# A change to a kernel

A Trainium2 kernel in raw Bass. Each change is traced through the code before it is run; then its result is given, and at the end why.

## The inputs

From the reference program:

~~~python
kernel_name = 'mk_rec_standalone_d1_rec_r8_9c35a6'
_drawn_inputs = setup_inputs
def setup_inputs(seed: int=0):
    np.random.seed(seed)
    _w = jnp.asarray
    def _rec_inputs():
        import jax
        import jax.numpy as jnp
        _rk = jax.random.key(seed)
        r_goods = -6.35064e-05 + 0.99983 * jax.random.normal(jax.random.fold_in(_rk, 1), (2048, 200, 32), jnp.float32)
        r_candidate_ad = -0.00499425 + 1.0058 * jax.random.normal(jax.random.fold_in(_rk, 2), (2048, 32), jnp.float32)
        return (r_goods, r_candidate_ad)
    r_goods, r_candidate_ad = _rec_inputs()
    def _L0_rec_setup():
        import jax, jax.numpy as jnp
        import numpy as np
        B, N, K = (1024, 200, 32)
        HID = 36
        IN_DIM = K * (K + 2)
        key = jax.random.key(seed)
        ks = jax.random.split(key, 4)
        candidate_ad = jax.random.normal(ks[0], (B, K), dtype=jnp.float32)
        goods = jax.random.normal(ks[1], (B, N, K), dtype=jnp.float32)
        W1 = jax.random.normal(ks[2], (IN_DIM, HID), dtype=jnp.float32) * (1.0 / np.sqrt(IN_DIM))
        b1 = jnp.zeros((HID,), dtype=jnp.float32)
        W2 = jax.random.normal(ks[3], (HID, 1), dtype=jnp.float32) * (1.0 / np.sqrt(HID))
        b2 = jnp.zeros((1,), dtype=jnp.float32)
        return {'candidate_ad': candidate_ad, 'goods': goods, 'W1': W1, 'b1': b1, 'W2': W2, 'b2': b2}
    _L0_rec_all = _L0_rec_setup()
    _L0_rec_in = {k: v for k, v in _L0_rec_all.items() if k in ('W1', 'b1', 'W2', 'b2')}
    del _L0_rec_all
    return {'r_goods': r_goods, 'r_candidate_ad': r_candidate_ad, 'L0_rec_W1': _L0_rec_in['W1'], 'L0_rec_b1': _L0_rec_in['b1'], 'L0_rec_W2': _L0_rec_in['W2'], 'L0_rec_b2': _L0_rec_in['b2']}
def setup_inputs(seed=0):
    import zlib
    import numpy as np
    out = dict(_drawn_inputs(seed))
    spreads = {'L0_rec_b1': (0.0, 0.352)}
    factors = {}
    for name, (base, spread) in spreads.items():
        noise = np.random.default_rng([zlib.crc32(name.encode()), seed]).standard_normal(out[name].shape)
        drawn = base * np.exp(spread * noise) if base else spread * noise
        out[name] = jnp.asarray(drawn.astype(out[name].dtype))
    for name, factor in factors.items():
        out[name] = (out[name] * factor).astype(out[name].dtype)
    return out
~~~

## The kernel

This version passes the check below.

~~~python
from contextlib import ExitStack
import concourse.bass as bass
from concourse import mybir
F32 = mybir.dt.float32
BF16 = mybir.dt.bfloat16
ALU = mybir.AluOpType
ACT = mybir.ActivationFunctionType
P = 128
B, N, K, H = 2048, 200, 32, 36
Q = 4
HALF_H = H // 2
ROWS = 3 * H + HALF_H
DUO_B = 7
U = 4
DUOS = 294
UNITS = 2 * DUOS
TILES = UNITS // U
BLOCK = 4
COL_TILES = 4
DUOS_C = BLOCK * U // 2 // COL_TILES
SLOTS = 16
TURNS = TILES // SLOTS
REST = TILES - TURNS * SLOTS
TURN_BLOCKS = SLOTS // BLOCK
BLOCKS = TURNS * TURN_BLOCKS
ACT_SLOTS = 8
BD_SLOTS = 4
SUM_LAG = 2
LAG = 10
PARTS = 3
CUT_AT = BLOCK + 2
MOVE_AT = 12
WIDE = 1
WIDE_SLOTS = 2 * BLOCK
WIDEN_AT = (0, 1, 2, 3)
LOAD = 1
STORE = 8
W1_CHUNKS = 6
BANK = 512
C_QMASK = 0
C_B1 = C_QMASK + Q
C_B2 = C_B1 + 2
C_W1B = C_B2 + 1
C_W1A = C_W1B + H
C_W2 = C_W1A + 2 * P
C_ALL = C_W2 + DUOS_C * 2 * 32
def build(nc, goods_t, cand_t, w1_outer, small, spread, out_t):
    with ExitStack() as ctx:
        def sb(name, shape, dt=F32):
            return ctx.enter_context(nc.sbuf_tensor(name, shape, dt))
        def ps(name, shape):
            return ctx.enter_context(nc.psum_tensor(name, shape, F32))
        def sem(name):
            return ctx.enter_context(nc.semaphore(name))
        goods = sb("goods", [P, SLOTS, U, N])
        act = sb("act", [P, ACT_SLOTS, U, N])
        wb = sb("wb", [P, H, DUOS, 2])
        bd = sb("bd", [P, BD_SLOTS, U, ROWS])
        consts = sb("consts", [P, C_ALL])
        spread_sb = sb("spread_sb", [PARTS * 32, DUOS_C * 2, P], BF16)
        bias = sb("bias", [P, DUOS, 2])
        wsum = sb("wsum", [P, 2, N])
        wide = sb("wide", [P, WIDE_SLOTS, WIDE, N])
        left = sb("left", [P, N])
        parts = sb("parts", [P, PARTS, N], BF16)
        stack = sb("stack", [PARTS * 32, 2, COL_TILES, N], BF16)
        out_stage = sb("out_stage", [P, SLOTS * U])
        act_flat = act[:, :, :, :].rearrange("p t u n -> p (t u n)")
        w1_bd = act_flat[:, 0:H * P].rearrange("p (h c) -> p h c", h=H)
        cand = act_flat[:, H * P:H * P + UNITS].rearrange("p (a d) -> p a d", a=2)
        qmask = consts[:, C_QMASK:C_QMASK + Q]
        b1 = consts[:, C_B1:C_B1 + 2]
        b2 = consts[:, C_B2:C_B2 + 1]
        w1_goods = consts[:, C_W1B:C_W1B + H]
        w1_cand = consts[:, C_W1A:C_W1A + 2 * P].rearrange("p (a c) -> p a c", a=2)
        w2 = consts[:, C_W2:C_ALL].rearrange("p (v c) -> p v c", c=32)
        bias_flat = bias[:, :, :].rearrange("p d a -> p (d a)")
        z_ps = [[ps(f"z_ps{a}{b}", [P, BANK]) for b in range(2)] for a in range(2)]
        w_ps = [ps(f"w_ps{a}", [P, BANK]) for a in range(2)]
        spread_ps = [ps(f"spread_ps{a}", [P, BANK]) for a in range(2)]
        wb_ps = [z_ps[0][0], z_ps[0][1], z_ps[1][0], z_ps[1][1]]
        consts_loaded = sem("consts_loaded")
        cand_loaded = sem("cand_loaded")
        spread_loaded = sem("spread_loaded")
        w1_loaded = [sem(f"w1_loaded{i}") for i in range(W1_CHUNKS)]
        goods_loaded = [sem(f"goods_loaded{i}") for i in range(SLOTS // LOAD)]
        stack_loaded = [sem(f"stack_loaded{m}") for m in range(COL_TILES)]
        wide_loaded = [sem(f"wide_loaded{i}") for i in range(WIDE_SLOTS)]
        out_stored = [sem(f"out_stored{i}") for i in range(SLOTS // STORE)]
        wb_made = sem("wb_made")
        wb_kept = [sem("wb_kept0"), sem("wb_kept1")]
        bias_made = sem("bias_made")
        bias_kept = sem("bias_kept")
        bd_ready = sem("bd_ready")
        z_done = sem("z_done")
        act_done = sem("act_done")
        w_made = sem("w_made")
        w_kept = sem("w_kept")
        part_step = sem("part_step")
        spread_done = sem("spread_done")
        pooled = sem("pooled")
        block = ctx.enter_context(nc.Block())
        def turns(eng, step):
            for u in range(SLOTS):
                step(0, u)
            with eng.Fori(1, TURNS) as turn:
                for u in range(SLOTS):
                    step(turn, u)
        def reached(turn, u, least):
            return not isinstance(turn, int) or SLOTS * turn + u >= least
        @block.sync
        def _(sp):
            sp.dma_start(cand, cand_t[:, :, :]).then_inc(cand_loaded, 16)
            step_h = H // W1_CHUNKS
            for c in range(W1_CHUNKS):
                sp.dma_start(w1_bd[:, c * step_h:(c + 1) * step_h, :],
                             w1_outer[:, c * step_h:(c + 1) * step_h, :]).then_inc(w1_loaded[c], 16)
            def move(k, half):
                sp.wait_ge(part_step, 3 * k + 3)
                for m in range(COL_TILES):
                    sp.dma_start(stack[:, half, m, :], parts[32 * m:32 * m + 32, :, :]).then_inc(stack_loaded[m], 16)
            def widen(half, v):
                for w in range(WIDE):
                    row = 32 * (v % 2 * 2 + w) + DUO_B * (v // 2)
                    sp.dma_start(wide[:, BLOCK * half + v, w, :],
                                 wsum[row:row + Q, half, :].unsqueeze(1).broadcast_to([Q, K, N])
                                 ).then_inc(wide_loaded[BLOCK * half + v], 16)
            def moves(turn, u):
                first = (u - MOVE_AT) // BLOCK * BLOCK
                if reached(turn, u, MOVE_AT):
                    if u - MOVE_AT == first:
                        move(TURN_BLOCKS * turn + first // BLOCK, (first // BLOCK) % 2)
                    for v in range(BLOCK):
                        if WIDEN_AT[v] == (u - MOVE_AT - first) and (turn is not TURNS or first + v < REST):
                            widen((first // BLOCK) % 2, v)
            def store(turn, offset, tiles):
                tile = SLOTS * turn + offset
                sp.wait_ge(pooled, 2 * (tile + tiles))
                sp.dma_start(out_t[:, bass.ds(U * tile, U * tiles)],
                             out_stage[:, U * offset:U * (offset + tiles)]).then_inc(out_stored[offset // STORE], 16)
            def step(turn, u):
                moves(turn, u)
                if u % STORE == STORE - 1 and reached(turn, u, SLOTS):
                    store(turn - 1, u + 1 - STORE, STORE)
                if u % LOAD == 0:
                    load(turn, u, LOAD)
            def load(turn, u, tiles):
                tile = SLOTS * turn + u
                if reached(turn, u, SLOTS):
                    sp.wait_ge(pooled, 2 * (tile - SLOTS + tiles))
                sp.dma_start(goods[:, u:u + tiles, :, :].rearrange("p t s n -> p (t s n)"),
                             goods_t[:, bass.ds(tile, tiles), :].rearrange("p t n -> p (t n)")
                             ).then_inc(goods_loaded[u // LOAD], 16)
            turns(sp, step)
            for u in range(MOVE_AT + REST):
                if u < REST and u % LOAD == 0:
                    load(TURNS, u, min(LOAD, REST - u))
                moves(TURNS, u)
            store(TURNS - 1, 0, STORE)
            store(TURNS - 1, STORE, STORE)
            store(TURNS, 0, REST)
            sp.wait_ge(out_stored[0], 16 * (TURNS + 1))
            sp.wait_ge(out_stored[1], 16 * TURNS)
        @block.gpsimd
        def _(pool):
            pool.wait_ge(consts_loaded, 16)
            pool.wait_ge(wb_kept[0], H)
            pool.wait_ge(wb_kept[1], H)
            def step(turn, u):
                slot = u % BD_SLOTS
                tile = SLOTS * turn + u
                if reached(turn, u, BD_SLOTS):
                    pool.wait_ge(z_done, 2 * (tile - BD_SLOTS) + 2)
                src = wb[:, :, bass.ds(U // 2 * tile, U // 2), :].rearrange("p h d a -> p (d a) h")
                nc.gpsimd.tensor_tensor(
                    bd[:, slot, :, 0:3 * H].rearrange("p u (q h) -> p u q h", q=3),
                    src.unsqueeze(2).broadcast_to([P, U, 3, H]),
                    qmask[:, 0:3].unsqueeze(1).unsqueeze(3).broadcast_to([P, U, 3, H]), ALU.mult).then_inc(bd_ready, 1)
                for a in range(2):
                    src = wb[:, HALF_H * a:HALF_H * (a + 1), bass.ds(U // 2 * tile, U // 2), a]
                    nc.gpsimd.tensor_tensor(
                        bd[:, slot, a::2, 3 * H:ROWS], src.rearrange("p h d -> p d h"),
                        qmask[:, 3:4].unsqueeze(1).broadcast_to([P, U // 2, HALF_H]), ALU.mult).then_inc(bd_ready, 1)
            turns(pool, step)
            for u in range(REST):
                step(TURNS, u)
        @block.tensor
        def _(pe):
            pe.wait_ge(cand_loaded, 16)
            for h in range(H):
                if h % (H // W1_CHUNKS) == 0:
                    pe.wait_ge(w1_loaded[h // (H // W1_CHUNKS)], 16)
                for a in range(2):
                    if h >= 2:
                        pe.wait_ge(wb_kept[a], h - 1)
                    nc.tensor.matmul(wb_ps[2 * (h % 2) + a][:, 0:DUOS], w1_bd[:, h, :], cand[:, a, :],
                                     start=True, stop=True).then_inc(wb_made, 1)
            pe.wait_ge(consts_loaded, 16)
            for a in range(2):
                nc.tensor.matmul(spread_ps[a][:, 0:DUOS], w1_cand[:, a, :], cand[:, a, :],
                                 start=True, stop=True).then_inc(bias_made, 1)
            pe.wait_ge(spread_loaded, 16)
            pe.wait_ge(bias_kept, 2)
            def row_sums(turn, v, a, tiles=2):
                tile = SLOTS * turn + v
                k = TURN_BLOCKS * turn + v // BLOCK
                if a == 0:
                    pe.wait_ge(act_done, 2 * (tile + tiles))
                    if v % BLOCK == 0 and (not isinstance(k, int) or k >= 2):
                        pe.wait_ge(w_kept, 2 * (k - 1))
                d = v % BLOCK // 2
                short = isinstance(tile, int) and tile + 2 > TILES
                for m in range(U // 2 * tiles):
                    last = nc.tensor.matmul(w_ps[v // BLOCK % 2][32 * m:32 * m + 32, 0:N], w2[0:ROWS, 2 * d + a, :],
                                            act[0:ROWS, (v + m // 2) % ACT_SLOTS, m % 2 * 2 + a, :],
                                            start=(d == 0 and a == 0),
                                            stop=(a == 1 and (d == DUOS_C - 1 or isinstance(tile, int)
                                                              and tile + 2 * tiles > TILES)),
                                            skip_group_check=True)
                last.then_inc(w_made, 1)
            def spread_half(turn, v, half):
                k = TURN_BLOCKS * turn + v // BLOCK
                tile = SLOTS * turn + v
                m, d = v % 2 * 2 + half, v % BLOCK // 2
                if v % BLOCK < 2:
                    pe.wait_ge(stack_loaded[m], 16 * (k + 1))
                if not isinstance(tile, int) or tile >= 1:
                    pe.wait_ge(pooled, 2 * (tile - 1) + half + 1)
                for a in range(1 if half < WIDE else 0, 2):
                    last = nc.tensor.matmul(spread_ps[half][:, N * a:N * a + N], spread_sb[:, 2 * d + a, :],
                                            stack[:, (v // BLOCK) % 2, m, :], start=True, stop=True)
                last.then_inc(spread_done, 1)
            def products(turn, u, half):
                tile = SLOTS * turn + u
                if half == 0:
                    if u % LOAD == 0:
                        pe.wait_ge(goods_loaded[u // LOAD], 16 * (turn + 1))
                    pe.wait_ge(bd_ready, 3 * tile + 3)
                if reached(turn, u, 2):
                    pe.wait_ge(act_done, 2 * (tile - 2) + half + 1)
                for a in range(2):
                    last = nc.tensor.matmul(z_ps[u % 2][half][0:ROWS, N * a:N * a + N],
                                            bd[:, u % BD_SLOTS, 2 * half + a, :], goods[:, u, 2 * half + a, :],
                                            start=True, stop=True)
                last.then_inc(z_done, 1)
            def step(turn, u):
                for half in range(2):
                    if reached(turn, u, LAG):
                        spread_half(turn, u - LAG, half)
                    products(turn, u, half)
                if reached(turn, u, SUM_LAG):
                    row_sums(turn, u - 2 - u % 2, u % 2)
            turns(pe, step)
            for u in range(REST):
                step(TURNS, u)
            row_sums(TURNS, 0, 1)
            for a in range(2):
                row_sums(TURNS, 2, a, tiles=1)
            for u in range(REST, LAG + REST):
                for half in range(2):
                    spread_half(TURNS, u - LAG, half)
        @block.scalar
        def _(sc):
            sc.dma_start(consts[:, :], small[:, :]).then_inc(consts_loaded, 16)
            sc.dma_start(spread_sb[:, :, :], spread[:, :, :]).then_inc(spread_loaded, 16)
            sc.wait_ge(consts_loaded, 16)
            for h in range(H):
                sc.wait_ge(wb_made, 2 * h + 2)
                nc.scalar.activation(wb[:, h, :, 1], wb_ps[2 * (h % 2) + 1][:, 0:DUOS], ACT.Identity,
                                     bias=w1_goods[:, h:h + 1]).then_inc(wb_kept[1], 1)
            sc.wait_ge(bias_kept, 2)
            def keep(k, bank, made=BLOCK):
                sc.wait_ge(w_made, BLOCK * k + made)
                if not isinstance(k, int) or k >= 1:
                    for m in range(COL_TILES):
                        sc.wait_ge(stack_loaded[m], 16 * k)
                nc.scalar.activation(wsum[:, bank, :], w_ps[bank][:, 0:N], ACT.Identity, bias=b2).then_inc(w_kept, 1)
                nc.scalar.activation(parts[:, 0, :], w_ps[bank][:, 0:N], ACT.Identity, bias=b2).then_inc(w_kept, 1)
            def step(turn, u):
                tile = SLOTS * turn + u
                if u % 4 == 0 and reached(turn, u, ACT_SLOTS):
                    sc.wait_ge(w_made, tile + 4 - ACT_SLOTS)
                for half in range(2):
                    sc.wait_ge(z_done, 2 * tile + half + 1)
                    for a in range(2):
                        last = nc.scalar.activation(act[0:ROWS, u % ACT_SLOTS, 2 * half + a, :],
                                                    z_ps[u % 2][half][0:ROWS, N * a:N * a + N], ACT.Sigmoid,
                                                    bias=bias_flat[0:ROWS, bass.ds(U * tile + 2 * half + a, 1)])
                    last.then_inc(act_done, 1)
                first = u + 1 - CUT_AT
                if first % BLOCK == 0 and reached(turn, u, CUT_AT - 1):
                    keep(TURN_BLOCKS * turn + first // BLOCK, first // BLOCK % 2)
            turns(sc, step)
            for u in range(REST):
                step(TURNS, u)
            keep(BLOCKS, 0, REST + 1)
        @block.vector
        def _(dve):
            dve.wait_ge(consts_loaded, 16)
            for h in range(H):
                dve.wait_ge(wb_made, 2 * h + 1)
                nc.vector.tensor_scalar(wb[:, h, :, 0], wb_ps[2 * (h % 2)][:, 0:DUOS], w1_goods[:, h:h + 1], None,
                                        ALU.add).then_inc(wb_kept[0], 1)
            for a in range(2):
                dve.wait_ge(bias_made, a + 1)
                nc.vector.tensor_scalar(bias[:, :, a], spread_ps[a][:, 0:DUOS], b1[:, a:a + 1], None,
                                        ALU.add).then_inc(bias_kept, 1)
            def cut(k, half):
                dve.wait_ge(w_kept, 2 * k + 2)
                nc.vector.tensor_tensor(left[:, :], wsum[:, half, :], parts[:, 0, :], ALU.subtract).then_inc(part_step, 1)
                dve.wait_ge(part_step, 3 * k + 1)
                nc.vector.tensor_copy(parts[:, 1, :], left[:, :]).then_inc(part_step, 1)
                dve.wait_ge(part_step, 3 * k + 2)
                nc.vector.tensor_tensor(parts[:, 2, :], left[:, :], parts[:, 1, :],
                                        ALU.subtract).then_inc(part_step, 1)
            def visits(turn, v):
                return SLOTS // WIDE_SLOTS * turn + v // WIDE_SLOTS
            def pool_tile(turn, v):
                tile = SLOTS * turn + v
                if v % STORE == 0 and (not isinstance(tile, int) or tile >= SLOTS):
                    dve.wait_ge(out_stored[v // STORE % 2], 16 * (turn + v // SLOTS))
                for half in range(2):
                    if half == 0:
                        dve.wait_ge(wide_loaded[v % WIDE_SLOTS], 16 * (WIDE * (visits(turn, v)) + WIDE))
                    dve.wait_ge(spread_done, 2 * tile + half + 1)
                    for a in range(2):
                        unit = 2 * half + a
                        column = v % SLOTS * U + unit
                        if half < WIDE and a == 0:
                            sums = wide[:, v % WIDE_SLOTS, half, :]
                        else:
                            sums = spread_ps[half][:, N * a:N * a + N]
                        last = nc.vector.tensor_tensor_reduce(
                            goods[:, v % SLOTS, unit, :], sums, goods[:, v % SLOTS, unit, :],
                            1.0, 0.0, ALU.mult, ALU.add, out_stage[:, column:column + 1])
                    last.then_inc(pooled, 1)
            def step(turn, u):
                if reached(turn, u, LAG):
                    pool_tile(turn, u - LAG)
                first = u - CUT_AT
                if first % BLOCK == 0 and reached(turn, u, CUT_AT):
                    cut(TURN_BLOCKS * turn + first // BLOCK, first // BLOCK % 2)
            turns(dve, step)
            for u in range(LAG + REST):
                pool_tile(TURNS, u - LAG)
                if u == CUT_AT - BLOCK:
                    cut(BLOCKS - 1, 1)
                if u == CUT_AT - 1:
                    cut(BLOCKS, 0)
def kernel(r_goods, r_candidate_ad, L0_rec_W1, L0_rec_b1, L0_rec_W2, L0_rec_b2):
    import numpy as np
    import concourse.bacc as bacc
    from concourse.bass_utils import run_bass_kernel_spmd
    f32 = np.float32
    w1 = np.asarray(L0_rec_W1)
    b1 = np.asarray(L0_rec_b1)
    w2 = np.asarray(L0_rec_W2)[:, 0]
    w1_cand, w1_goods, w1_out = w1[:K], w1[K:2 * K], w1[2 * K:].reshape(K, K, H)
    batch_of = np.array([[DUO_B * d + (q if a == 0 else 4 + q if q < 3 else 3) for q in range(Q)]
                         for d in range(DUOS) for a in range(2)])
    goods = np.zeros((DUO_B * DUOS, N, K), f32)
    goods[:B] = np.asarray(r_goods)
    cands = np.zeros((DUO_B * DUOS, K), f32)
    cands[:B] = np.asarray(r_candidate_ad)
    goods_t = np.ascontiguousarray(goods[batch_of].transpose(1, 3, 0, 2)).reshape(P, TILES, U * N)
    cand_t = np.ascontiguousarray(
        cands[batch_of].reshape(DUOS, 2, Q, K).transpose(2, 3, 1, 0)).reshape(P, 2, DUOS)
    w1_outer = np.zeros((Q, K, H, Q, K), f32)
    w1a = np.zeros((Q, K, 2, P), f32)
    b1c = np.zeros((P, 2), f32)
    w2c = np.zeros((P, DUOS_C, 2, 32), f32)
    qmask = np.zeros((Q, K, Q), f32)
    spread = np.zeros((32, PARTS, DUOS_C, 2, Q, K), mybir.dt.np(BF16))
    for q in range(Q):
        w1_outer[q, :, :, q, :] = w1_out.transpose(0, 2, 1)
        qmask[q, :, q] = 1.0
        for a in range(2):
            hs = slice(0, H) if q < 3 else slice(HALF_H * a, HALF_H * (a + 1))
            rows = slice(H * q, H * q + H) if q < 3 else slice(3 * H, ROWS)
            w1a[q, :, a, rows] = w1_cand[:, hs]
            b1c[rows, a] = b1[hs]
            for d in range(DUOS_C):
                batch = DUO_B * d + batch_of[a, q]
                w2c[rows, d, a, batch] = w2[hs]
                spread[batch, :, d, a, q, :] = 1.0
    small = np.zeros((P, C_ALL), f32)
    small[:, C_QMASK:C_B1] = qmask.reshape(P, Q)
    small[:, C_B1:C_B2] = b1c
    small[:, C_B2] = np.asarray(L0_rec_b2)[0]
    small[:, C_W1B:C_W1A] = np.tile(w1_goods, (Q, 1))
    small[:, C_W1A:C_W2] = w1a.reshape(P, 2 * P)
    small[:, C_W2:C_ALL] = w2c.reshape(P, DUOS_C * 2 * 32)
    nc = bacc.Bacc("TRN2", target_bir_lowering=False, num_devices=1)
    arrays, args = {}, []
    for name, a in (("goods_t", goods_t), ("cand_t", cand_t), ("w1_outer", w1_outer.reshape(P, H, P)),
                    ("small", small), ("spread", spread.reshape(PARTS * 32, DUOS_C * 2, P))):
        arrays[name] = a
        args.append(nc.dram_tensor(name, a.shape, mybir.dt.from_np(a.dtype), kind="ExternalInput").ap())
    out_t = nc.dram_tensor("out_t", (P, UNITS), F32, kind="ExternalOutput").ap()
    build(nc, *args, out_t)
    r = run_bass_kernel_spmd(nc, [arrays], core_ids=[0])
    got = np.asarray(r.results[0]["out_t"]).reshape(Q, K, DUOS, 2).transpose(2, 3, 0, 1)
    batches = np.concatenate((got[:, 0], got[:, 1, 0:3]), axis=1)
    return np.ascontiguousarray(batches.reshape(DUO_B * DUOS, K)[:B])
~~~

## The check

Each version is built for the chip and then run in the instruction-level simulator with its race detector on. The run must end, and the outputs must be finite and agree with the reference within bounds. A version can fail by a data race, a semaphore race, a deadlock, NaN or inf, wrong values, a read of memory that it has not written, or a refusal by the build. The simulator fills memory that was never written with NaN and refuses most reads of bytes that still belong to an earlier tile.

## Change 1, to the kernel above

~~~diff
--- before.py
+++ after.py
@@ -25,20 +25,21 @@
 BLOCKS = TURNS * TURN_BLOCKS
 ACT_SLOTS = 8
 BD_SLOTS = 4
+TAIL = TURNS * SLOTS - BLOCK
 SUM_LAG = 2
 LAG = 10
 PARTS = 3
 CUT_AT = BLOCK + 2
 MOVE_AT = 12
-WIDE = 1
+BY_DMA = (2, 1)
 WIDE_SLOTS = 2 * BLOCK
-WIDEN_AT = (0, 1, 2, 3)
 LOAD = 1
 STORE = 8
 W1_CHUNKS = 6
 BANK = 512
 C_QMASK = 0
-C_B1 = C_QMASK + Q
+C_SHORT = C_QMASK + 3 * U
+C_B1 = C_SHORT + 2
 C_B2 = C_B1 + 2
 C_W1B = C_B2 + 1
 C_W1A = C_W1B + H
@@ -59,16 +60,17 @@
         consts = sb("consts", [P, C_ALL])
         spread_sb = sb("spread_sb", [PARTS * 32, DUOS_C * 2, P], BF16)
         bias = sb("bias", [P, DUOS, 2])
-        wsum = sb("wsum", [P, 2, N])
-        wide = sb("wide", [P, WIDE_SLOTS, WIDE, N])
+        wsum = sb("wsum", [P, TURN_BLOCKS, N])
+        wide = sb("wide", [P, WIDE_SLOTS, 2, N])
         left = sb("left", [P, N])
-        parts = sb("parts", [P, PARTS, N], BF16)
+        parts = sb("parts", [P, 2, PARTS, N], BF16)
         stack = sb("stack", [PARTS * 32, 2, COL_TILES, N], BF16)
         out_stage = sb("out_stage", [P, SLOTS * U])
         act_flat = act[:, :, :, :].rearrange("p t u n -> p (t u n)")
         w1_bd = act_flat[:, 0:H * P].rearrange("p (h c) -> p h c", h=H)
         cand = act_flat[:, H * P:H * P + UNITS].rearrange("p (a d) -> p a d", a=2)
-        qmask = consts[:, C_QMASK:C_QMASK + Q]
+        qmask = consts[:, C_QMASK:C_SHORT].rearrange("p (u b) -> p u b", b=3)
+        short_mask = consts[:, C_SHORT:C_B1]
         b1 = consts[:, C_B1:C_B1 + 2]
         b2 = consts[:, C_B2:C_B2 + 1]
         w1_goods = consts[:, C_W1B:C_W1B + H]
@@ -84,7 +86,7 @@
         spread_loaded = sem("spread_loaded")
         w1_loaded = [sem(f"w1_loaded{i}") for i in range(W1_CHUNKS)]
         goods_loaded = [sem(f"goods_loaded{i}") for i in range(SLOTS // LOAD)]
-        stack_loaded = [sem(f"stack_loaded{m}") for m in range(COL_TILES)]
+        stack_loaded = [[sem(f"stack_loaded{i}{m}") for m in range(COL_TILES)] for i in range(2)]
         wide_loaded = [sem(f"wide_loaded{i}") for i in range(WIDE_SLOTS)]
         out_stored = [sem(f"out_stored{i}") for i in range(SLOTS // STORE)]
         wb_made = sem("wb_made")
@@ -108,6 +110,16 @@
                     step(turn, u)
         def reached(turn, u, least):
             return not isinstance(turn, int) or SLOTS * turn + u >= least
+        def moved(turn, b):
+            return 16 * (TURN_BLOCKS // 2 * turn + b // 2 + 1)
+        def at_end(turn, v):
+            return isinstance(turn, int) and SLOTS * turn + v >= TAIL
+        def by_dma(turn, v):
+            return 0 if at_end(turn, v) else BY_DMA[v % 2]
+        def spreads(turn, v, half):
+            if at_end(turn, v):
+                return 3 * TAIL // 2 + 2 * (SLOTS * turn + v - TAIL) + half + 1
+            return 3 * SLOTS // 2 * turn + 3 * (v // 2) + 2 * (v % 2) + half
         @block.sync
         def _(sp):
             sp.dma_start(cand, cand_t[:, :, :]).then_inc(cand_loaded, 16)
@@ -115,24 +127,26 @@
             for c in range(W1_CHUNKS):
                 sp.dma_start(w1_bd[:, c * step_h:(c + 1) * step_h, :],
                              w1_outer[:, c * step_h:(c + 1) * step_h, :]).then_inc(w1_loaded[c], 16)
-            def move(k, half):
-                sp.wait_ge(part_step, 3 * k + 3)
-                for m in range(COL_TILES):
-                    sp.dma_start(stack[:, half, m, :], parts[32 * m:32 * m + 32, :, :]).then_inc(stack_loaded[m], 16)
-            def widen(half, v):
-                for w in range(WIDE):
-                    row = 32 * (v % 2 * 2 + w) + DUO_B * (v // 2)
-                    sp.dma_start(wide[:, BLOCK * half + v, w, :],
-                                 wsum[row:row + Q, half, :].unsqueeze(1).broadcast_to([Q, K, N])
-                                 ).then_inc(wide_loaded[BLOCK * half + v], 16)
+            def move(turn, b):
+                sp.wait_ge(part_step, 3 * (TURN_BLOCKS * turn + b) + 3)
+                if isinstance(turn, int) and turn == TURNS and b == 0:
+                    sp.wait_ge(spread_done, spreads(TURNS, -1, 1))
+                for m in range(0 if at_end(turn, BLOCK * b) else 1, COL_TILES):
+                    sp.dma_start(stack[:, b % 2, m, :],
+                                 parts[32 * m:32 * m + 32, b % 2, :, :]).then_inc(stack_loaded[b % 2][m], 16)
+            def widen(b, v, units):
+                slot = BLOCK * (b % 2) + v
+                for w in range(units):
+                    row = 32 * (v % 2 * 2) + DUO_B * (v // 2) + 3 * w
+                    sp.dma_start(wide[:, slot, w, :],
+                                 wsum[row:row + Q, b % TURN_BLOCKS, :].unsqueeze(1).broadcast_to([Q, K, N])
+                                 ).then_inc(wide_loaded[slot], 16)
             def moves(turn, u):
-                first = (u - MOVE_AT) // BLOCK * BLOCK
                 if reached(turn, u, MOVE_AT):
-                    if u - MOVE_AT == first:
-                        move(TURN_BLOCKS * turn + first // BLOCK, (first // BLOCK) % 2)
-                    for v in range(BLOCK):
-                        if WIDEN_AT[v] == (u - MOVE_AT - first) and (turn is not TURNS or first + v < REST):
-                            widen((first // BLOCK) % 2, v)
+                    b, v = (u - MOVE_AT) // BLOCK, (u - MOVE_AT) % BLOCK
+                    if v == 0:
+                        move(turn, b)
+                    widen(b, v, by_dma(turn, BLOCK * b + v))
             def store(turn, offset, tiles):
                 tile = SLOTS * turn + offset
                 sp.wait_ge(pooled, 2 * (tile + tiles))
@@ -152,7 +166,7 @@
                              goods_t[:, bass.ds(tile, tiles), :].rearrange("p t n -> p (t n)")
                              ).then_inc(goods_loaded[u // LOAD], 16)
             turns(sp, step)
-            for u in range(MOVE_AT + REST):
+            for u in range(MOVE_AT + 1):
                 if u < REST and u % LOAD == 0:
                     load(TURNS, u, min(LOAD, REST - u))
                 moves(TURNS, u)
@@ -173,14 +187,15 @@
                     pool.wait_ge(z_done, 2 * (tile - BD_SLOTS) + 2)
                 src = wb[:, :, bass.ds(U // 2 * tile, U // 2), :].rearrange("p h d a -> p (d a) h")
                 nc.gpsimd.tensor_tensor(
-                    bd[:, slot, :, 0:3 * H].rearrange("p u (q h) -> p u q h", q=3),
+                    bd[:, slot, :, 0:3 * H].rearrange("p u (b h) -> p u b h", b=3),
                     src.unsqueeze(2).broadcast_to([P, U, 3, H]),
-                    qmask[:, 0:3].unsqueeze(1).unsqueeze(3).broadcast_to([P, U, 3, H]), ALU.mult).then_inc(bd_ready, 1)
+                    qmask.unsqueeze(3).broadcast_to([P, U, 3, H]), ALU.mult).then_inc(bd_ready, 1)
                 for a in range(2):
                     src = wb[:, HALF_H * a:HALF_H * (a + 1), bass.ds(U // 2 * tile, U // 2), a]
                     nc.gpsimd.tensor_tensor(
                         bd[:, slot, a::2, 3 * H:ROWS], src.rearrange("p h d -> p d h"),
-                        qmask[:, 3:4].unsqueeze(1).broadcast_to([P, U // 2, HALF_H]), ALU.mult).then_inc(bd_ready, 1)
+                        short_mask[:, a:a + 1].unsqueeze(1).broadcast_to([P, U // 2, HALF_H]),
+                        ALU.mult).then_inc(bd_ready, 1)
             turns(pool, step)
             for u in range(REST):
                 step(TURNS, u)
@@ -219,14 +234,16 @@
                                             skip_group_check=True)
                 last.then_inc(w_made, 1)
             def spread_half(turn, v, half):
-                k = TURN_BLOCKS * turn + v // BLOCK
                 tile = SLOTS * turn + v
                 m, d = v % 2 * 2 + half, v % BLOCK // 2
+                first = by_dma(turn, v) if half == 0 else 0
+                if first == 2:
+                    return
                 if v % BLOCK < 2:
-                    pe.wait_ge(stack_loaded[m], 16 * (k + 1))
+                    pe.wait_ge(stack_loaded[v // BLOCK % 2][m], 16 if m == 0 else moved(turn, v // BLOCK))
                 if not isinstance(tile, int) or tile >= 1:
                     pe.wait_ge(pooled, 2 * (tile - 1) + half + 1)
-                for a in range(1 if half < WIDE else 0, 2):
+                for a in range(first, 2):
                     last = nc.tensor.matmul(spread_ps[half][:, N * a:N * a + N], spread_sb[:, 2 * d + a, :],
                                             stack[:, (v // BLOCK) % 2, m, :], start=True, stop=True)
                 last.then_inc(spread_done, 1)
@@ -269,13 +286,13 @@
                 nc.scalar.activation(wb[:, h, :, 1], wb_ps[2 * (h % 2) + 1][:, 0:DUOS], ACT.Identity,
                                      bias=w1_goods[:, h:h + 1]).then_inc(wb_kept[1], 1)
             sc.wait_ge(bias_kept, 2)
-            def keep(k, bank, made=BLOCK):
-                sc.wait_ge(w_made, BLOCK * k + made)
-                if not isinstance(k, int) or k >= 1:
-                    for m in range(COL_TILES):
-                        sc.wait_ge(stack_loaded[m], 16 * k)
-                nc.scalar.activation(wsum[:, bank, :], w_ps[bank][:, 0:N], ACT.Identity, bias=b2).then_inc(w_kept, 1)
-                nc.scalar.activation(parts[:, 0, :], w_ps[bank][:, 0:N], ACT.Identity, bias=b2).then_inc(w_kept, 1)
+            def keep(turn, b, made=BLOCK):
+                sc.wait_ge(w_made, BLOCK * (TURN_BLOCKS * turn + b) + made)
+                if not isinstance(turn, int) or TURN_BLOCKS * turn + b >= 2:
+                    for m in range(1, COL_TILES):
+                        sc.wait_ge(stack_loaded[b % 2][m], moved(turn, b - 2))
+                for kept in (wsum[:, b % TURN_BLOCKS, :], parts[:, b % 2, 0, :]):
+                    nc.scalar.activation(kept, w_ps[b % 2][:, 0:N], ACT.Identity, bias=b2).then_inc(w_kept, 1)
             def step(turn, u):
                 tile = SLOTS * turn + u
                 if u % 4 == 0 and reached(turn, u, ACT_SLOTS):
@@ -289,11 +306,11 @@
                     last.then_inc(act_done, 1)
                 first = u + 1 - CUT_AT
                 if first % BLOCK == 0 and reached(turn, u, CUT_AT - 1):
-                    keep(TURN_BLOCKS * turn + first // BLOCK, first // BLOCK % 2)
+                    keep(turn, first // BLOCK)
             turns(sc, step)
             for u in range(REST):
                 step(TURNS, u)
-            keep(BLOCKS, 0, REST + 1)
+            keep(TURNS, 0, REST + 1)
         @block.vector
         def _(dve):
             dve.wait_ge(consts_loaded, 16)
@@ -305,13 +322,14 @@
                 dve.wait_ge(bias_made, a + 1)
                 nc.vector.tensor_scalar(bias[:, :, a], spread_ps[a][:, 0:DUOS], b1[:, a:a + 1], None,
                                         ALU.add).then_inc(bias_kept, 1)
-            def cut(k, half):
+            def cut(turn, b):
+                k, half = TURN_BLOCKS * turn + b, b % 2
                 dve.wait_ge(w_kept, 2 * k + 2)
-                nc.vector.tensor_tensor(left[:, :], wsum[:, half, :], parts[:, 0, :], ALU.subtract).then_inc(part_step, 1)
+                nc.vector.tensor_tensor(left[:, :], wsum[:, b % TURN_BLOCKS, :], parts[:, half, 0, :], ALU.subtract).then_inc(part_step, 1)
                 dve.wait_ge(part_step, 3 * k + 1)
-                nc.vector.tensor_copy(parts[:, 1, :], left[:, :]).then_inc(part_step, 1)
+                nc.vector.tensor_copy(parts[:, half, 1, :], left[:, :]).then_inc(part_step, 1)
                 dve.wait_ge(part_step, 3 * k + 2)
-                nc.vector.tensor_tensor(parts[:, 2, :], left[:, :], parts[:, 1, :],
+                nc.vector.tensor_tensor(parts[:, half, 2, :], left[:, :], parts[:, half, 1, :],
                                         ALU.subtract).then_inc(part_step, 1)
             def visits(turn, v):
                 return SLOTS // WIDE_SLOTS * turn + v // WIDE_SLOTS
@@ -320,14 +338,16 @@
                 if v % STORE == 0 and (not isinstance(tile, int) or tile >= SLOTS):
                     dve.wait_ge(out_stored[v // STORE % 2], 16 * (turn + v // SLOTS))
                 for half in range(2):
-                    if half == 0:
-                        dve.wait_ge(wide_loaded[v % WIDE_SLOTS], 16 * (WIDE * (visits(turn, v)) + WIDE))
-                    dve.wait_ge(spread_done, 2 * tile + half + 1)
+                    units = by_dma(turn, v) if half == 0 else 0
+                    if units:
+                        dve.wait_ge(wide_loaded[v % WIDE_SLOTS], 16 * units * (visits(turn, v) + 1))
+                    if units < 2:
+                        dve.wait_ge(spread_done, spreads(turn, v, half))
                     for a in range(2):
                         unit = 2 * half + a
                         column = v % SLOTS * U + unit
-                        if half < WIDE and a == 0:
-                            sums = wide[:, v % WIDE_SLOTS, half, :]
+                        if a < units:
+                            sums = wide[:, v % WIDE_SLOTS, a, :]
                         else:
                             sums = spread_ps[half][:, N * a:N * a + N]
                         last = nc.vector.tensor_tensor_reduce(
@@ -339,14 +359,14 @@
                     pool_tile(turn, u - LAG)
                 first = u - CUT_AT
                 if first % BLOCK == 0 and reached(turn, u, CUT_AT):
-                    cut(TURN_BLOCKS * turn + first // BLOCK, first // BLOCK % 2)
+                    cut(turn, first // BLOCK)
             turns(dve, step)
             for u in range(LAG + REST):
                 pool_tile(TURNS, u - LAG)
                 if u == CUT_AT - BLOCK:
-                    cut(BLOCKS - 1, 1)
-                if u == CUT_AT - 1:
-                    cut(BLOCKS, 0)
+                    cut(TURNS, -1)
+                if u == REST + 1:
+                    cut(TURNS, 0)
 def kernel(r_goods, r_candidate_ad, L0_rec_W1, L0_rec_b1, L0_rec_W2, L0_rec_b2):
     import numpy as np
     import concourse.bacc as bacc
@@ -356,7 +376,7 @@
     b1 = np.asarray(L0_rec_b1)
     w2 = np.asarray(L0_rec_W2)[:, 0]
     w1_cand, w1_goods, w1_out = w1[:K], w1[K:2 * K], w1[2 * K:].reshape(K, K, H)
-    batch_of = np.array([[DUO_B * d + (q if a == 0 else 4 + q if q < 3 else 3) for q in range(Q)]
+    batch_of = np.array([[DUO_B * d + q + 3 * a for q in range(Q)]
                          for d in range(DUOS) for a in range(2)])
     goods = np.zeros((DUO_B * DUOS, N, K), f32)
     goods[:B] = np.asarray(r_goods)
@@ -369,14 +389,19 @@
     w1a = np.zeros((Q, K, 2, P), f32)
     b1c = np.zeros((P, 2), f32)
     w2c = np.zeros((P, DUOS_C, 2, 32), f32)
-    qmask = np.zeros((Q, K, Q), f32)
+    qmask = np.zeros((Q, K, U // 2, 2, 3), f32)
+    short_mask = np.zeros((Q, K, 2), f32)
     spread = np.zeros((32, PARTS, DUOS_C, 2, Q, K), mybir.dt.np(BF16))
     for q in range(Q):
         w1_outer[q, :, :, q, :] = w1_out.transpose(0, 2, 1)
-        qmask[q, :, q] = 1.0
         for a in range(2):
-            hs = slice(0, H) if q < 3 else slice(HALF_H * a, HALF_H * (a + 1))
-            rows = slice(H * q, H * q + H) if q < 3 else slice(3 * H, ROWS)
+            whole = q - a
+            if q + 3 * a == 3:
+                hs, rows = slice(HALF_H * a, HALF_H * (a + 1)), slice(3 * H, ROWS)
+                short_mask[q, :, a] = 1.0
+            else:
+                hs, rows = slice(0, H), slice(H * whole, H * whole + H)
+                qmask[q, :, :, a, whole] = 1.0
             w1a[q, :, a, rows] = w1_cand[:, hs]
             b1c[rows, a] = b1[hs]
             for d in range(DUOS_C):
@@ -384,7 +409,8 @@
                 w2c[rows, d, a, batch] = w2[hs]
                 spread[batch, :, d, a, q, :] = 1.0
     small = np.zeros((P, C_ALL), f32)
-    small[:, C_QMASK:C_B1] = qmask.reshape(P, Q)
+    small[:, C_QMASK:C_SHORT] = qmask.reshape(P, 3 * U)
+    small[:, C_SHORT:C_B1] = short_mask.reshape(P, 2)
     small[:, C_B1:C_B2] = b1c
     small[:, C_B2] = np.asarray(L0_rec_b2)[0]
     small[:, C_W1B:C_W1A] = np.tile(w1_goods, (Q, 1))
@@ -400,5 +426,5 @@
     build(nc, *args, out_t)
     r = run_bass_kernel_spmd(nc, [arrays], core_ids=[0])
     got = np.asarray(r.results[0]["out_t"]).reshape(Q, K, DUOS, 2).transpose(2, 3, 0, 1)
-    batches = np.concatenate((got[:, 0], got[:, 1, 0:3]), axis=1)
+    batches = np.concatenate((got[:, 0], got[:, 1, 1:]), axis=1)
     return np.ascontiguousarray(batches.reshape(DUO_B * DUOS, K)[:B])
~~~

### Trace

1. Hunks in order.
- Constants: TAIL = 9*16-4 = 140, BY_DMA = (2, 1); consts grows to hold the 12-column qmask and 2-column short mask.
- Buffers: wsum gets 4 slots, wide 2 units per slot, parts 2 halves; stack_loaded becomes 2x4 semaphores.
- Helpers: moved, at_end, by_dma, spreads.
- SP: move and widen rewritten, with a spread_done wait; tail loop of 13.
- Pool: new mask operands.
- PE: spread_half skips half 0 when two units come by DMA.
- ACT: keep waits for the move two blocks back.
- DVE: cut and pool_tile use new indices and counts; last cut at u = 4.
- Host: batch_of, masks, weight rows, output gather.

2. Space per partition: goods 51200, act 25600, wb 84672, bd 8064, consts 437*4 = 1748, spread_sb 1024, bias 2352, wsum 3200, wide 12800, left 800, parts 2400, stack 3200, out_stage 256. The sum is 197316 bytes, far below about 208 KiB. PSUM still has eight banks.

3. Does the new packing give the same mathematics? `q + 3 * a` gives batches 0..3 for a=0 and 3..6 for a=1. Batch 3 is (q=3,a=0) and (q=0,a=1); exactly these take the short half of H. Otherwise `whole = q - a` lies in 0..2. The qmask columns (U//2, 2, 3) match bd's unit order (d a). w2c adds both halves of batch 3 into one row. The output takes rows 0..3, then `got[:, 1, 1:]`, batches 4..6. The values agree.

4. Are the Pool operands legal? `qmask.unsqueeze(3)` is [P,4,3,36] over written consts, the same rank as the output and src; everything is in SBUF. short_mask broadcasts to [P,2,18]. Consts are waited for at the start.

5. Widen rows: row_sums puts tile v, half 0 in column tile m = v%2*2, at rows 7*(v//2)+batch. `row = 32 * (v % 2 * 2) + DUO_B * (v // 2) + 3 * w` starts at batch 3w and takes 4 rows, matching a = w.

6. spread_done counts: tile 0 adds one (half 1), tile 1 adds two. spreads gives 1, 2, 3. At v=-10 of turn 1 (tile 6): 24-15+0+1 = 10, and three pairs plus one is 10. Tile 139 half 1: 216-9+2+1 = 210. Tile 140 half 0 is at_end: 211. Consistent. Within Fori turn 8 the largest spread tile is 133, so a register turn never needs at_end.

7. wide_loaded: a slot is tile%8, so its parity fixes one or two DMAs per visit. The wait is 16*units*(visits+1): 32 for tile 0, 16 for tile 1, 64 for tile 8. Both DMAs of an even visit must finish to fill the count, since the next visit is not issued early. Widen for t runs after load t+11, which waits for tile t-5 to be pooled. In the tail, tile 139 reuses tile 131's slot and loads only cover 130. move(34) before it waits for cut 34, which follows pooling of tile 132. Closed.

8. stack_loaded: moved counts k//2+1. k=35 gives 18, k=36 gives 19, k=1 (turn 1, b=-3) gives 1. Column m=0 is moved only for k=35 and 36, one per half, and waited with 16. Even tiles before 140 never read m=0. Closed.

9. Who frees stack? move(k) follows cut(k), which follows pooling through first(k)-4; block k-2 ends at first(k)-5. For k=35, cut at u=2 follows tile 136 and block 33 ends at 135. For k=36, cut at u=4 follows only tile 138, while block 34 ends at 139. The extra wait `spreads(TURNS, -1, 1)` is tile 143: 210+6+2 = 218, beyond 139. Stronger than needed, and safe.

10. Could that wait deadlock? Tile 143's spread needs pooled 142, move(35) and no later SP work. DVE reaches 142 at u=8, after cut(36), which needs keep(36): w_made 148 and move(34). The out_stored wait needing a later store is at tile 144. No cycle.

11. wsum: keep(k+4) overwrites rows that widen DMAs of block k read. keep(k+4) waits for move(k+2), hence cut(k+2), which follows pooling through first(k)+4; pooling waited for wide_loaded of block k. Ordered by completion, not by issue.

12. parts: keep(k) waits for `for m in range(1, COL_TILES)` of move(k-2). The m=0 read occurs only in moves 35 and 36, which have no successor. DVE's writes of pieces 1 and 2 follow w_kept, so they inherit this.

13. left: keep no longer waits for move(k-1); can cut(k) overwrite left while cut(k-1) reads it? In steady state the pool_tile in the same step waits for a spread depending on move(k-1). For cut(36), tile 138's spread waits for pooled 276, increments issued after cut(35) on DVE's FIFO queue. The Trainium skill's PSUM page calls the ScalarE/VectorE queues strict FIFO. Write after read holds.

14. Even tiles skip spread_done for half 0; can pooling overwrite goods before PE reads them? wide_loaded follows move's part_step wait, then w_kept, w_made, act_done and z_done of that tile. Closed. spread_ps[0] reuse at tile 140 waits for pooled 279, exactly tile 139 half 0's read.

15. ACT progress: keep(35) waits 272 for move(33), SP tail u=0. SP there needs pooled 128, done by DVE in turn 8 at u=10 before any need of keep(35). No cycle.

16. No fault is found. The riskiest new access is move(36) writing stack half 0; the added wait on spread_done 218 closes it. The version is forecast to pass, with some residual doubt over left in the tail.

Verdict before the run: it passes the check (chance of passing: 88 in 100).

### Result

The version passed the check.

## Why change 1 passed

A near version failed with a data race:

~~~text
RaceCondition: Single-core race (core 0)
WRITE(wsum) without proper synchronization with prior op READ(wsum) that updates wide_loaded1 to 288, but this WRITE only waited on wide_loaded1 >= 272. The prior op is SDMA packets on HWDGE queue of SP (qSPDynamicHW) engines 0,1,2,3 (#447 on engine 0).
Prior Instruction I-386 :  SP DMACopy out=[dt.float32@wide_set+200:[[1600, 128], [1, 1], [1, 200]]] in=[dt.float32@wsum_set+25600:[[400, 4], [0, 32], [1, 200]]] queue=qSPDynamicHW mode=Copy oob_is_err=True cce_op=AluOpType.bypass single_packet=False ant_dge_precooked=False  update:S[wide_loaded1]+=16
[cut]
~~~

From that version to this one (the hunks that bear on the fault; 10 others are left out):

~~~diff
--- before.py
+++ after.py
@@ -26,10 +26,11 @@
 ACT_SLOTS = 8
 BD_SLOTS = 4
+TAIL = TURNS * SLOTS - BLOCK
 SUM_LAG = 2
-LAG = 9
+LAG = 10
 PARTS = 3
 CUT_AT = BLOCK + 2
 MOVE_AT = 12
-WIDE = 1
+BY_DMA = (2, 1)
 WIDE_SLOTS = 2 * BLOCK
 LOAD = 1
@@ -59,6 +61,6 @@
         spread_sb = sb("spread_sb", [PARTS * 32, DUOS_C * 2, P], BF16)
         bias = sb("bias", [P, DUOS, 2])
-        wsum = sb("wsum", [P, 2, N])
-        wide = sb("wide", [P, WIDE_SLOTS, WIDE, N])
+        wsum = sb("wsum", [P, TURN_BLOCKS, N])
+        wide = sb("wide", [P, WIDE_SLOTS, 2, N])
         left = sb("left", [P, N])
         parts = sb("parts", [P, 2, PARTS, N], BF16)
@@ -121,13 +130,16 @@
             def move(turn, b):
                 sp.wait_ge(part_step, 3 * (TURN_BLOCKS * turn + b) + 3)
-                for m in range(COL_TILES):
+                if isinstance(turn, int) and turn == TURNS and b == 0:
+                    sp.wait_ge(spread_done, spreads(TURNS, -1, 1))
+                for m in range(0 if at_end(turn, BLOCK * b) else 1, COL_TILES):
                     sp.dma_start(stack[:, b % 2, m, :],
                                  parts[32 * m:32 * m + 32, b % 2, :, :]).then_inc(stack_loaded[b % 2][m], 16)
-            def widen(half, v, units):
+            def widen(b, v, units):
+                slot = BLOCK * (b % 2) + v
                 for w in range(units):
-                    row = 32 * (v % 2 * 2 + w) + DUO_B * (v // 2)
-                    sp.dma_start(wide[:, BLOCK * half + v, w, :],
-                                 wsum[row:row + Q, half, :].unsqueeze(1).broadcast_to([Q, K, N])
-                                 ).then_inc(wide_loaded[BLOCK * half + v], 16)
+                    row = 32 * (v % 2 * 2) + DUO_B * (v // 2) + 3 * w
+                    sp.dma_start(wide[:, slot, w, :],
+                                 wsum[row:row + Q, b % TURN_BLOCKS, :].unsqueeze(1).broadcast_to([Q, K, N])
+                                 ).then_inc(wide_loaded[slot], 16)
             def moves(turn, u):
                 if reached(turn, u, MOVE_AT):
@@ -135,5 +147,5 @@
                     if v == 0:
                         move(turn, b)
-                    widen(b % 2, v, by_dma(turn, BLOCK * b + v))
+                    widen(b, v, by_dma(turn, BLOCK * b + v))
             def store(turn, offset, tiles):
                 tile = SLOTS * turn + offset
@@ -274,7 +290,7 @@
                 sc.wait_ge(w_made, BLOCK * (TURN_BLOCKS * turn + b) + made)
                 if not isinstance(turn, int) or TURN_BLOCKS * turn + b >= 2:
-                    for m in range(COL_TILES):
+                    for m in range(1, COL_TILES):
                         sc.wait_ge(stack_loaded[b % 2][m], moved(turn, b - 2))
-                for kept in (wsum[:, b % 2, :], parts[:, b % 2, 0, :]):
+                for kept in (wsum[:, b % TURN_BLOCKS, :], parts[:, b % 2, 0, :]):
                     nc.scalar.activation(kept, w_ps[b % 2][:, 0:N], ACT.Identity, bias=b2).then_inc(w_kept, 1)
             def step(turn, u):
@@ -310,5 +326,5 @@
                 k, half = TURN_BLOCKS * turn + b, b % 2
                 dve.wait_ge(w_kept, 2 * k + 2)
-                nc.vector.tensor_tensor(left[:, :], wsum[:, half, :], parts[:, half, 0, :], ALU.subtract).then_inc(part_step, 1)
+                nc.vector.tensor_tensor(left[:, :], wsum[:, b % TURN_BLOCKS, :], parts[:, half, 0, :], ALU.subtract).then_inc(part_step, 1)
                 dve.wait_ge(part_step, 3 * k + 1)
                 nc.vector.tensor_copy(parts[:, half, 1, :], left[:, :]).then_inc(part_step, 1)
~~~

The weakest place is the reuse of `wsum`. SP's `widen` DMAs read it, while ACT's `keep` waits for `w_made` and, of the DMA semaphores, only for `stack_loaded` of block b-2, which comes from a `move` issued before that block's `widen` calls.

The near version had two `wsum` slots. Its message fits tile 137: row 64 (25600 / 400), slot 1, visit 18 (288 / 16), so block 34. The writer is keep(36), the only later write to slot 0. Its waits cover move(34). With LAG 9, PE's last `spread_half` before it is tile 137, which proves only tile 136 pooled. That leaves `wide_loaded1` at 272.

Now `wsum[:, b % TURN_BLOCKS, :]` has four slots, so keep(36) overwrites block 32. It waits for move(34), hence cut(34), which DVE issues after pooling tile 132. DVE had by then waited for every `wide_loaded` count of block 32.

With two slots, the older passing kernel had keep(36) wait for move(35), issued after block 34's widens. That likely protected it: the Trainium skill's DMA page says an engine's semaphore write lands after all its earlier writes.

The deciding rule, that an engine may overwrite the source of a DMA on an HWDGE queue only after that DMA's completion is waited for, directly, through a chain or by way of a later DMA on the same queue and engines, comes from the message and the DMA page.

On a chip. No chip run of this version is shown, and a pass in the simulator leaves that open.

The trace in hindsight. Step 11 decided it: keep(k+4) follows move(k+2) and cut(k+2), and so pooling through first(k)+4, beyond block k's last tile first(k)+3. Recounted for k = 32: cut(34) comes in the DVE step of tile 142, after pool_tile of tile 132.

The recounts agree: 197316 bytes, spread counts 10, 210 and 218, and 272 for move(33).

Step 16 calls move(36) the riskiest access, while the near run broke at `wsum`, which step 11 had closed. The doubt over `left` is settled for the simulator by the pass; the waits in step 13 already order it. The near version's PE lines are not printed; the count to tile 137 takes them to be as in the printed kernels, and the 272 in the message agrees with it.

To carry over. When a producer's wait names an early DMA of a block, check every later DMA reading the same buffer: count slots and find the chain to each reader's completion, in the shortened tail as well as the steady loop.
